# A change to a kernel

A Trainium2 kernel in Tile for eight cores. Each change is traced through the code before it is run; then its result is given, and at the end why.

## The inputs

From the reference program:

~~~python
kernel_name = 'mk_cond_resid_d4_seqx_r2_b9a6c9'
~~~

The reference program's inputs, by name, type and shape, before any split over the cores:

~~~text
x: bfloat16 [128, 128, 2048]
cond_128: bfloat16 [128, 128]
fside_S_0: bfloat16 [128]
L0_cond_weight: bfloat16 [128, 32, 9]
L0_cond_c_weight: bfloat16 [128, 128]
L1_cond_W0: bfloat16 [128, 128]
L1_cond_b0: bfloat16 [128]
L1_cond_W1: bfloat16 [128, 128]
L1_cond_b1: bfloat16 [128]
L1_cond_W2: bfloat16 [128, 8]
L1_cond_b2: bfloat16 [8]
L1_cond_weight: bfloat16 [8, 128, 128, 1]
L1_cond_bias_k: bfloat16 [8, 128]
L2_cond_W0: bfloat16 [128, 128]
L2_cond_b0: bfloat16 [128]
L2_cond_W1: bfloat16 [128, 128]
L2_cond_b1: bfloat16 [128]
L2_cond_W2: bfloat16 [128, 8]
L2_cond_b2: bfloat16 [8]
L2_cond_weight: bfloat16 [8, 128, 128, 1]
L2_cond_bias_k: bfloat16 [8, 128]
L3_cond_weight: bfloat16 [128, 32, 9]
L3_cond_c_weight: bfloat16 [128, 128]
~~~

## The kernel

This version passes the check below.

~~~python
from contextlib import ExitStack
from concourse import bass, mybir
from concourse.libnrt import ArmIdentity, get_dma_mask_from_physical
from concourse.masks import make_identity
NB = 18
NSLOT = 4
NRING = 9
NARMS = 128
L = 2048
H = L // 4
BF = mybir.dt.bfloat16
F32 = mybir.dt.float32
ACTF = mybir.ActivationFunctionType
ALU = mybir.AluOpType
AX = mybir.AxisListType
ET = mybir.EngineType
def input_shard_spec():
    return {}
def _routes():
    arms = [ArmIdentity(k, n=NARMS) for k in range(NARMS)]
    return {a.logical: a for a in arms}
def kernel(tc, ins, outs):
    nc = tc.nc
    out = outs[0]
    x = ins["x"]
    with ExitStack() as es:
        pool = es.enter_context(tc.tile_pool(name="keep", bufs=1))
        pbig = es.enter_context(tc.tile_pool(name="pbig", bufs=6, space=bass.MemoryType.PSUM))
        psml = es.enter_context(tc.tile_pool(name="psml", bufs=2, space=bass.MemoryType.PSUM))
        def ps_small(shape, dt, name):
            return psml.tile(shape, dt, name=name, tag="psml")
        def pbig_tile(name, shape=(128, H), dt=F32):
            return pbig.tile(list(shape), dt, name=name, tag="pbig")
        def sb(name, shape, dt=BF, tag=None):
            return pool.tile(shape, dt, name=name, tag=tag or name)
        def pair(name, shape, dt=BF):
            return [sb(f"{name}{i}", shape, dt) for i in range(2)]
        rbuf = sb("rbuf", [128, NSLOT, 7, L])
        o_ring = [sb(f"o{i}", [128, L]) for i in range(NRING)]
        xn = pair("xn", [128, L])
        X_t = pair("X", [128, 4, 514])
        P_t = pair("P", [128, 4, 514])
        y_t = pair("y", [128, 4, H])
        acc_t = pair("acc", [128, 128], F32)
        m0_t = pair("m0", [128, 129])
        m1_t = pair("m1", [128, 128])
        MT_t = pair("MT", [128, 128])
        bm_t = pair("bm", [128, 4], F32)
        ident = sb("ident", [128, 129])
        cond = sb("cond", [128, 128])
        W0 = pair("W0", [128, 128])
        W1 = pair("W1", [128, 128])
        W2 = sb("W2", [128, 2, 8])
        brow = sb("brow", [1, 5, 128])
        b2row = sb("b2row", [1, 2, 8])
        bk = sb("bk", [8, 2, 128])
        wn = pair("wn", [128, 32, 9])
        wp = pair("wp", [128, 16, 32])
        cw = pair("cw", [128, 128])
        wk = pair("wk", [128, 8, 128])
        w2T = sb("w2T", [128, 8, 128])
        Wt = pair("Wt", [128, 12, 128])
        onesb = sb("onesb", [1, 128])
        warm = sb("warm", [1, 8], F32)
        S = sb("S", [128, 4, 32])
        G = sb("G", [128, 4], F32)
        condT = sb("condT", [128, NB])
        bias = sb("bias", [128, 2, NB], F32)
        ex = sb("ex", [128, 2, NB, 8], F32)
        att = sb("att", [128, 2, NB, 8], F32)
        rs = sb("rs", [128, 2, NB], F32)
        bkT = sb("bkT", [128, 2, 8], F32)
        bv = sb("bv", [128, 2, NB], F32)
        b1v = sb("b1v", [128, NB])
        b2rep = sb("b2rep", [128, 4, NB], F32)
        dg = o_ring[NRING - 1][:].rearrange("p (i k c) -> p i k c", i=2, k=8)
        zeros = o_ring[0]
        ident_sq = ident[:, 0:128]
        def load_x(r, p):
            b = p * 2 + r if r < 2 else p * 16 + (r - 2)
            nc.sync.dma_start(out=xn[r % 2][:], in_=x[bass.ds(b, 1), :, :].rearrange("o c l -> (o c) l"))
        def load_wk(i):
            nc.sync.dma_start(
                out=wk[i][:],
                in_=ins[f"L{i + 1}_cond_weight"][:, :, :, :].rearrange("k o i u -> o k (i u)"),
            )
        phys = _routes()
        es.enter_context(tc.manual_schedule())
        nc.vector.memset(zeros[:, 0:128], 0.0)
        nc.scalar.dma_start(out=cond[:], in_=ins["cond_128"][:, :])
        nc.sync.dma_start(out=wn[0][:], in_=ins["L0_cond_weight"][:, :, :])
        pid_sp = nc.sync.partition_id()
        for i in (0, 1):
            nc.scalar.dma_start(out=W0[i][:], in_=ins[f"L{i + 1}_cond_W0"][:, :])
        for i in (0, 1):
            nc.scalar.dma_start(out=W1[i][:], in_=ins[f"L{i + 1}_cond_W1"][:, :])
        load_x(0, pid_sp)
        nc.sync.dma_start(out=cw[0][:], in_=ins["L0_cond_c_weight"][:, :])
        load_wk(0)
        load_wk(1)
        for i in (0, 1):
            nc.gpsimd.dma_start(out=brow[:, i, :], in_=ins[f"L{i + 1}_cond_b0"][:].unsqueeze(0))
        nc.gpsimd.memset(ident[:, 128:129], 0.0)
        make_identity(nc, ident_sq)
        for i in (0, 1):
            nc.gpsimd.dma_start(out=brow[:, 2 + i, :], in_=ins[f"L{i + 1}_cond_b1"][:].unsqueeze(0))
        for i in (0, 1):
            nc.gpsimd.dma_start(out=W2[:, i, :], in_=ins[f"L{i + 1}_cond_W2"][:, :])
        for i in (0, 1):
            nc.gpsimd.dma_start(out=b2row[:, i, :], in_=ins[f"L{i + 1}_cond_b2"][:].unsqueeze(0))
        nc.gpsimd.dma_start(out=brow[:, 4, :], in_=ins["fside_S_0"][:].unsqueeze(0))
        for i in (0, 1):
            nc.gpsimd.dma_start(out=bk[:, i, :], in_=ins[f"L{i + 1}_cond_bias_k"][:, :])
        nc.vector.memset(onesb[:], 1.0)
        for P in X_t + P_t:
            nc.vector.memset(P[:, :, 0:1], 0.0)
            nc.vector.memset(P[:, :, 513:514], 0.0)
        for w in wp:
            nc.vector.memset(w[:, 0:3, :], 0.0)
            nc.vector.memset(w[:, 12:16, :], 0.0)
        nc.vector.memset(G[:], 0.0)
        for g in range(4):
            nc.vector.memset(G[32 * g : 32 * g + 32, g : g + 1], 1.0)
        nc.scalar.activation(warm[:], onesb[:, 0:8], ACTF.Gelu)
        pid = nc.partition_id()
        load_x(1, pid_sp)
        nc.sync.dma_start(out=wn[1][:], in_=ins["L3_cond_weight"][:, :, :])
        nc.sync.dma_start(out=cw[1][:], in_=ins["L3_cond_c_weight"][:, :])
        def warm_pe(n):
            pz = ps_small([128, 128], F32, "pz")
            for _ in range(n):
                nc.tensor.matmul(pz[:], lhsT=zeros[:, 0:128], rhs=zeros[:, 0:128], start=True, stop=True)
        def evac(eng, o, i, b=None):
            if eng == "A":
                if b is None:
                    nc.scalar.copy(o, i)
                else:
                    nc.scalar.activation(o, i, ACTF.Identity, bias=b)
            elif b is None:
                nc.vector.tensor_copy(o, i)
            else:
                nc.vector.tensor_scalar(o, i, b, None, op0=ALU.add)
        def wp_fill(i, eng):
            eng.tensor_copy(wp[i][:, 3:12, :], wn[i][:].rearrange("p c t -> p t c"))
            eng.tensor_tensor(wp[i][:, 7, :], wp[i][:, 7, :], S[:, 0, :], op=ALU.add)
        def conv_weights(i, engs):
            for a in range(0, 12, 4):
                pw = pbig_tile("pw", (128, 4, 128), BF)
                for b in range(4):
                    nc.tensor.transpose(
                        pw[:, b, :],
                        wp[i][:, a + b : a + b + 4, :].rearrange("p t c -> p (t c)"),
                        ident_sq,
                    )
                evac(engs[a // 4], Wt[i][:, a : a + 4, :], pw[:])
        def conv_bias(i):
            pc = ps_small([128, 128], BF, "pc")
            nc.tensor.transpose(pc[:], cw[i][:], ident_sq)
            cwT = sb(f"cwT{i}", [128, 128])
            nc.vector.tensor_copy(cwT[:], pc[:])
            pb = ps_small([128, NB], F32, "pb")
            nc.tensor.matmul(pb[:], lhsT=cwT[:], rhs=condT[:], start=True, stop=False)
            nc.tensor.matmul(pb[:], lhsT=brow[:, 4, :], rhs=onesb[:, 0:NB], start=False, stop=True)
            nc.vector.tensor_copy(bias[:, i, :], pb[:])
        def mlp(W, rhs, rows, h):
            ph = ps_small([128, 2, NB], F32, "ph")
            for i in (0, 1):
                nc.tensor.matmul(ph[:, i, :], lhsT=W[i][:], rhs=rhs(i), start=True, stop=False)
                nc.tensor.matmul(
                    ph[:, i, :], lhsT=brow[:, rows + i, :], rhs=onesb[:, 0:NB], start=False, stop=True
                )
            nc.scalar.activation(h[:], ph[:], ACTF.Gelu)
        def logits(r0, n):
            lg = ps_small([128, 2, n, 8], F32, "lg")
            direct = n <= 2
            for i in (0, 1):
                for r in range(n):
                    if direct:
                        nc.tensor.matmul(
                            lg[:, i, r, :], lhsT=onesb[:], rhs=b2row[:, i, :], start=True, stop=False
                        )
                    nc.tensor.matmul(
                        lg[:, i, r, :],
                        lhsT=h2[:, i, r0 + r : r0 + r + 1].broadcast_to([128, 128]),
                        rhs=W2[:, i, :],
                        start=not direct,
                        stop=True,
                    )
            return lg
        def softmax(lg, r0, n):
            mx = sb(f"mx{r0}", [128, 2, n], F32)
            d = sb(f"d{r0}", [128, 2, n, 8], F32)
            e = ex[:, :, r0 : r0 + n, :]
            src = lg
            if n > 2:
                pb2 = ps_small([128, 2, 8], F32, "pb2")
                nc.tensor.matmul(pb2[:], lhsT=onesb[:], rhs=b2row[:], start=True, stop=True)
                b2all = sb("b2all", [128, 2, 8], F32)
                nc.vector.tensor_copy(b2all[:], pb2[:])
                nc.vector.tensor_tensor(
                    d[:], lg[:], b2all[:].unsqueeze(2).broadcast_to([128, 2, n, 8]), op=ALU.add
                )
                src = d
            nc.vector.tensor_reduce(mx[:], src[:], axis=AX.X, op=ALU.max)
            nc.vector.tensor_tensor(
                d[:], src[:], mx[:].unsqueeze(3).broadcast_to([128, 2, n, 8]), op=ALU.subtract
            )
            nc.scalar.activation(e, d[:], ACTF.Exp)
        def normalise(r0, n):
            rr = slice(r0, r0 + n)
            mx = sb(f"sm{r0}", [128, 2, n], F32)
            nc.vector.tensor_reduce(mx[:], ex[:, :, rr, :], axis=AX.X, op=ALU.add)
            nc.vector.reciprocal(rs[:, :, rr], mx[:])
        def attention(r0, n):
            rr = slice(r0, r0 + n)
            nc.vector.tensor_tensor(
                att[:, :, rr, :],
                ex[:, :, rr, :],
                rs[:, :, rr].unsqueeze(3).broadcast_to([128, 2, n, 8]),
                op=ALU.mult,
            )
        def mix_bias(r0, n):
            rr = slice(r0, r0 + n)
            pr = sb(f"pr{r0}", [128, 2, n, 8], F32, tag=f"d{r0}")
            nc.vector.tensor_tensor(
                pr[:], att[:, :, rr, :], bkT[:].unsqueeze(2).broadcast_to([128, 2, n, 8]), op=ALU.mult
            )
            nc.vector.tensor_reduce(bv[:, :, rr], pr[:], axis=AX.X, op=ALU.add)
            nc.vector.tensor_copy(b1v[:, rr], bv[:, 0, rr])
            gb = sb(f"gb{r0}", [128, 4, n])
            nc.vector.tensor_tensor(
                gb[:],
                G[:].unsqueeze(2).broadcast_to([128, 4, n]),
                bv[:, 1, rr].unsqueeze(1).broadcast_to([128, 4, n]),
                op=ALU.mult,
            )
            p4 = ps_small([128, 4, n], F32, "p4")
            nc.tensor.matmul(p4[:], lhsT=S[:].rearrange("p a b -> p (a b)"), rhs=gb[:], start=True, stop=True)
            nc.vector.tensor_copy(b2rep[:, :, rr], p4[:])
        def mats_mm(r):
            m0, m1, MT, bm = m0_t[r % 2], m1_t[r % 2], MT_t[r % 2], bm_t[r % 2]
            pm = ps_small([128, 132], F32, "pm")
            nc.tensor.matmul(pm[:, 0:128], lhsT=m0[:, 0:128], rhs=m1[:], start=True, stop=True)
            for g in range(4):
                for j in range(4):
                    nc.tensor.matmul(
                        pm[32 * j : 32 * j + 32, 128 + g : 129 + g],
                        lhsT=m1[:, 32 * g : 32 * g + 32],
                        rhs=b1v[:, r : r + 1],
                        start=True,
                        stop=True,
                    )
            nc.scalar.copy(MT[:], pm[:, 0:128])
            nc.vector.tensor_tensor(bm[:], pm[:, 128:132], b2rep[:, :, r], op=ALU.add)
        def stt_ops(r):
            ops = []
            for k in range(8):
                for i, w in ((0, wk[0]), (1, w2T)):
                    m = (m0_t, m1_t)[i][r % 2][:, 0:128]
                    acc = acc_t[i]
                    def op(i=i, k=k, w=w, m=m, acc=acc):
                        nc.vector.scalar_tensor_tensor(
                            m if k == 7 else acc[:],
                            w[:, k, :],
                            att[:, i, r, k : k + 1],
                            ident_sq if k == 0 else acc[:],
                            op0=ALU.mult,
                            op1=ALU.add,
                        )
                    ops.append(op)
            return ops
        queue = []
        def pop(n):
            for _ in range(min(n, len(queue))):
                queue.pop(0)()
        def poly_g(r, g, eng):
            ps = pbig_tile("psx")
            xv = xn[r % 2][:].rearrange("p (m j) -> p j m", j=4)
            for j in range(4):
                nc.tensor.matmul(
                    ps[32 * j : 32 * j + 32, :],
                    lhsT=ident[:, 32 * g : 32 * g + 32],
                    rhs=xv[:, j, :],
                    start=True,
                    stop=True,
                )
            evac(eng, X_t[r % 2][:, g, 1:513], ps[:])
        def conv_jp(i, r, jp, eng):
            src = (X_t, P_t)[i][r % 2]
            if i == 0:
                dst = y_t[r % 2][:, jp, :]
            else:
                dst = o_ring[r % NRING][:].rearrange("p (m j) -> p m j", j=4)[:, :, jp]
            ps = pbig_tile("psc")
            for s in range(3):
                for g in range(4):
                    nc.tensor.matmul(
                        ps[32 * g : 32 * g + 32, :],
                        lhsT=Wt[i][:, 4 * s - jp + 3, 32 * g : 32 * g + 32],
                        rhs=src[:, g, s : s + H],
                        start=s == 0,
                        stop=s == 2,
                    )
            evac(eng, dst, ps[:], bias[:, i, r : r + 1])
        def mix_g(r, g, eng):
            y, MT, bm = y_t[r % 2], MT_t[r % 2], bm_t[r % 2]
            ps = pbig_tile("psm")
            for j in range(4):
                nc.tensor.matmul(
                    ps[32 * j : 32 * j + 32, :],
                    lhsT=MT[:, 32 * g : 32 * g + 32],
                    rhs=y[:, j, :],
                    start=True,
                    stop=True,
                )
            evac(eng, P_t[r % 2][:, g, 1:513], ps[:], bm[:, g : g + 1])
        def body(r, hi, after_mix=None):
            for g in range(4):
                mix_g(r, g, "ADAA"[g])
                if g == 1:
                    pop(4)
            if after_mix:
                after_mix()
            if r + 1 < hi:
                for jp in range(4):
                    conv_jp(0, r + 1, jp, "ADAA"[jp])
                    if jp == 1:
                        pop(4)
            if r + 2 < hi:
                for g in range(4):
                    poly_g(r + 2, g, "ADAA"[g])
                    if g == 1:
                        pop(4)
                if r + 4 < hi:
                    load_x(r + 4, pid)
            for jp in range(4):
                conv_jp(1, r, jp, "ADAA"[jp])
                if jp == 1:
                    pop(16)
                    if r + 1 < hi:
                        mats_mm(r + 1)
            if r + 2 < hi:
                queue.extend(stt_ops(r + 2))
        warm_pe(14)
        pt = ps_small([128, 128], BF, "pt")
        nc.tensor.transpose(pt[:], cond[:], ident_sq)
        nc.vector.tensor_copy(condT[:, 0:2], pt[:, bass.ds(pid * 2, 2)])
        nc.vector.tensor_copy(condT[:, 2:NB], pt[:, bass.ds(pid * 16, 16)])
        for g in range(4):
            q = slice(32 * g, 32 * g + 32)
            nc.vector.tensor_copy(S[q, :, :], ident[q, q].unsqueeze(1).broadcast_to([32, 4, 32]))
        wp_fill(0, nc.vector)
        warm_pe(8)
        conv_weights(0, "ADA")
        h1 = sb("h1", [128, 2, NB])
        h2 = sb("h2", [128, 2, NB])
        warm_pe(4)
        mlp(W0, lambda i: condT[:], 0, h1)
        poly_g(0, 0, "A")
        poly_g(0, 1, "D")
        mlp(W1, lambda i: h1[:, i, :], 2, h2)
        nc.scalar.activation(warm[:], onesb[:, 0:8], ACTF.Exp)
        poly_g(0, 2, "D")
        poly_g(0, 3, "A")
        lg = logits(0, 2)
        softmax(lg, 0, 2)
        conv_bias(0)
        for k in range(8):
            nc.vector.tensor_scalar(dg[:, 0, k, :], ident_sq, ex[:, 0, 0, k : k + 1], None, op0=ALU.mult)
        for k in range(8):
            nc.gpsimd.tensor_scalar(dg[:, 1, k, :], ident_sq, ex[:, 1, 0, k : k + 1], None, op0=ALU.mult)
        wp_fill(1, nc.gpsimd)
        conv_jp(0, 0, 0, "A")
        conv_jp(0, 0, 1, "A")
        conv_jp(0, 0, 2, "A")
        normalise(0, 2)
        pa = ps_small([128, 256], F32, "pa")
        for k in range(8):
            nc.tensor.matmul(pa[:, 0:128], lhsT=dg[:, 0, k, :], rhs=wk[0][:, k, :], start=k == 0, stop=k == 7)
        conv_jp(0, 0, 3, "D")
        for k in range(8):
            nc.tensor.matmul(pa[:, 128:256], lhsT=wk[1][:, k, :], rhs=dg[:, 1, k, :], start=k == 0, stop=k == 7)
        for i, m in ((0, m0_t[0]), (1, m1_t[0])):
            nc.vector.scalar_tensor_tensor(
                m[:, 0:128],
                pa[:, 128 * i : 128 * i + 128],
                rs[:, i, 0:1],
                ident_sq,
                op0=ALU.mult,
                op1=ALU.add,
            )
        pk = ps_small([128, 2, 8], BF, "pk")
        for i in (0, 1):
            nc.tensor.transpose(pk[:, i, :], bk[:, i, :], ident[0:8, 0:8])
        nc.vector.tensor_copy(bkT[:], pk[:])
        attention(0, 2)
        mix_bias(0, 2)
        mats_mm(0)
        conv_weights(1, "DAD")
        conv_bias(1)
        for a in (0, 4):
            pw = pbig_tile("pw2", (128, 4, 128), BF)
            for b in range(4):
                nc.tensor.transpose(pw[:, b, :], wk[1][:, a + b, :], ident_sq)
            evac("AD"[a // 4], w2T[:, a : a + 4, :], pw[:])
        for g in range(4):
            poly_g(1, g, "ADAD"[g])
        queue.extend(stt_ops(1))
        def rest():
            lg = logits(2, NB - 2)
            softmax(lg, 2, NB - 2)
            normalise(2, NB - 2)
            attention(2, NB - 2)
            mix_bias(2, NB - 2)
        with tc.collective(replica_groups=[list(range(8))], shared_outs=[rbuf[:]], sems=2 * NSLOT + 1) as cc:
            recv, credit, done = cc.sems[:NSLOT], cc.sems[NSLOT : 2 * NSLOT], cc.sems[2 * NSLOT]
            def exchange(lo, hi):
                for arm in tc.SwitchCoreId(engines=[ET.Pool, ET.SP], n=NARMS):
                    rank = arm.logical % 8
                    base = arm.logical - rank
                    root = phys[base]
                    if rank != 0:
                        mask = get_dma_mask_from_physical(int(arm), int(root))
                        for r in range(lo, hi):
                            s = r % NSLOT
                            if r >= NSLOT:
                                cc.wait_inc(credit[s], 1, block_collective=True)
                            cc.remote_dma(
                                rbuf[:, s, rank - 1, :],
                                o_ring[r % NRING][:],
                                remote_sem=recv[s],
                                pid=root.pa.pnc,
                                routing_id=root.pa.rid,
                                dma_engine_mask=mask,
                            )
                        continue
                    peers = [phys[base + p] for p in range(1, 8)]
                    tot = sum(bin(get_dma_mask_from_physical(int(q), int(arm))).count("1") for q in peers)
                    if lo == 0:
                        for r in range(2):
                            nc.sync.dma_start(out=out[r, :, :], in_=o_ring[r][:])
                    sent = 0
                    for r in range(lo, hi):
                        s = r % NSLOT
                        cc.wait_inc(recv[s], tot, acquire=[rbuf[:, s, :, :]])
                        for p in range(1, 8):
                            b = 2 * p + r if r < 2 else 16 * p + r - 2
                            nc.sync.dma_start(out=out[b, :, :], in_=rbuf[:, s, p - 1, :])
                        if r + NSLOT < NB:
                            for p, q in enumerate(peers):
                                m = get_dma_mask_from_physical(int(arm), int(q))
                                cc.remote_sem_update(
                                    credit[s],
                                    pid=q.pa.pnc,
                                    routing_id=q.pa.rid,
                                    dma_engine_mask=m & -m,
                                    release=[rbuf[:, s, p, :]],
                                    local_sem=done,
                                )
                                sent += 1
                    if sent:
                        cc.wait_inc(done, sent, block_collective=True)
            cut = NRING
            with tc.If(pid > 0) as cmp:
                state = list(queue)
                load_x(2, pid)
                load_x(3, pid)
                for r in range(cut):
                    body(r, NB, rest if r == 0 else None)
                saved = list(queue)
            with cmp.Else():
                queue[:] = state
                for r in range(2):
                    body(r, 2)
            queue[:] = saved
            exchange(0, cut)
            with tc.If(pid > 0):
                for r in range(cut, NB):
                    body(r, NB)
            exchange(cut, NB)
~~~

## The check

Each version is built for the chip and then run in the instruction-level simulator with its race detector on. The run must end, and the outputs must be finite and agree with the reference within bounds. A version can fail by a data race, a semaphore race, a deadlock, NaN or inf, wrong values, a read of memory that it has not written, or a refusal by the build. The simulator fills memory that was never written with NaN and refuses most reads of bytes that still belong to an earlier tile. Tile gives a tile its slot at its first write; tiles of one tag take their slots in the order in which the code first writes them, while other ready work may be reordered; a deadlock over slots is found when the kernel is built.

## Change 1, to the kernel above

~~~diff
--- before.py
+++ after.py
@@ -156,7 +156,7 @@
         def conv_bias(i):
             pc = ps_small([128, 128], BF, "pc")
             nc.tensor.transpose(pc[:], cw[i][:], ident_sq)
-            cwT = sb(f"cwT{i}", [128, 128])
+            cwT = sb(f"cwT{i}", [128, 128], tag="cwT")
             nc.vector.tensor_copy(cwT[:], pc[:])
             pb = ps_small([128, NB], F32, "pb")
             nc.tensor.matmul(pb[:], lhsT=cwT[:], rhs=condT[:], start=True, stop=False)
@@ -172,7 +172,7 @@
             nc.scalar.activation(h[:], ph[:], ACTF.Gelu)
         def logits(r0, n):
             lg = ps_small([128, 2, n, 8], F32, "lg")
-            direct = n <= 2
+            direct = n == 1
             for i in (0, 1):
                 for r in range(n):
                     if direct:
@@ -187,25 +187,27 @@
                         stop=True,
                     )
             return lg
-        def softmax(lg, r0, n):
+        def shifted_logits(src, r0, n, b2=None):
             mx = sb(f"mx{r0}", [128, 2, n], F32)
             d = sb(f"d{r0}", [128, 2, n, 8], F32)
-            e = ex[:, :, r0 : r0 + n, :]
-            src = lg
-            if n > 2:
-                pb2 = ps_small([128, 2, 8], F32, "pb2")
-                nc.tensor.matmul(pb2[:], lhsT=onesb[:], rhs=b2row[:], start=True, stop=True)
-                b2all = sb("b2all", [128, 2, 8], F32)
-                nc.vector.tensor_copy(b2all[:], pb2[:])
+            if b2 is not None:
                 nc.vector.tensor_tensor(
-                    d[:], lg[:], b2all[:].unsqueeze(2).broadcast_to([128, 2, n, 8]), op=ALU.add
+                    d[:], src[:], b2[:].unsqueeze(2).broadcast_to([128, 2, n, 8]), op=ALU.add
                 )
                 src = d
             nc.vector.tensor_reduce(mx[:], src[:], axis=AX.X, op=ALU.max)
             nc.vector.tensor_tensor(
                 d[:], src[:], mx[:].unsqueeze(3).broadcast_to([128, 2, n, 8]), op=ALU.subtract
             )
-            nc.scalar.activation(e, d[:], ACTF.Exp)
+            return d
+        def exp_by_tanh(d, r0, n):
+            t = sb(f"t{r0}", [128, 2, n, 8], F32)
+            nc.scalar.activation(t[:], d[:], ACTF.Tanh, scale=0.5)
+            nc.vector.tensor_scalar(d[:], t[:], -1.0, 1.0, op0=ALU.mult, op1=ALU.add)
+            nc.vector.reciprocal(d[:], d[:])
+            nc.vector.scalar_tensor_tensor(
+                ex[:, :, r0 : r0 + n, :], t[:], 1.0, d[:], op0=ALU.add, op1=ALU.mult
+            )
         def normalise(r0, n):
             rr = slice(r0, r0 + n)
             mx = sb(f"sm{r0}", [128, 2, n], F32)
@@ -285,48 +287,46 @@
                     stop=True,
                 )
             evac(eng, X_t[r % 2][:, g, 1:513], ps[:])
-        def conv_jp(i, r, jp, eng):
+        def conv_jp(i, r, jp, eng, lo=0, hi=H):
             src = (X_t, P_t)[i][r % 2]
             if i == 0:
-                dst = y_t[r % 2][:, jp, :]
+                dst = y_t[r % 2][:, jp, lo:hi]
             else:
-                dst = o_ring[r % NRING][:].rearrange("p (m j) -> p m j", j=4)[:, :, jp]
+                dst = o_ring[r % NRING][:].rearrange("p (m j) -> p m j", j=4)[:, lo:hi, jp]
             ps = pbig_tile("psc")
             for s in range(3):
                 for g in range(4):
                     nc.tensor.matmul(
-                        ps[32 * g : 32 * g + 32, :],
+                        ps[32 * g : 32 * g + 32, 0 : hi - lo],
                         lhsT=Wt[i][:, 4 * s - jp + 3, 32 * g : 32 * g + 32],
-                        rhs=src[:, g, s : s + H],
+                        rhs=src[:, g, s + lo : s + hi],
                         start=s == 0,
                         stop=s == 2,
                     )
-            evac(eng, dst, ps[:], bias[:, i, r : r + 1])
-        def mix_g(r, g, eng):
+            evac(eng, dst, ps[:, 0 : hi - lo], bias[:, i, r : r + 1])
+        def mix_g(r, g, eng, lo=0, hi=H):
             y, MT, bm = y_t[r % 2], MT_t[r % 2], bm_t[r % 2]
             ps = pbig_tile("psm")
             for j in range(4):
                 nc.tensor.matmul(
-                    ps[32 * j : 32 * j + 32, :],
+                    ps[32 * j : 32 * j + 32, 0 : hi - lo],
                     lhsT=MT[:, 32 * g : 32 * g + 32],
-                    rhs=y[:, j, :],
+                    rhs=y[:, j, lo:hi],
                     start=True,
                     stop=True,
                 )
-            evac(eng, P_t[r % 2][:, g, 1:513], ps[:], bm[:, g : g + 1])
-        def body(r, hi, after_mix=None):
+            evac(eng, P_t[r % 2][:, g, 1 + lo : 1 + hi], ps[:, 0 : hi - lo], bm[:, g : g + 1])
+        def body(r, hi, poly_ahead=True, bias_late=False):
             for g in range(4):
                 mix_g(r, g, "ADAA"[g])
                 if g == 1:
                     pop(4)
-            if after_mix:
-                after_mix()
             if r + 1 < hi:
                 for jp in range(4):
                     conv_jp(0, r + 1, jp, "ADAA"[jp])
                     if jp == 1:
                         pop(4)
-            if r + 2 < hi:
+            if r + 2 < hi and poly_ahead:
                 for g in range(4):
                     poly_g(r + 2, g, "ADAA"[g])
                     if g == 1:
@@ -337,47 +337,54 @@
                 conv_jp(1, r, jp, "ADAA"[jp])
                 if jp == 1:
                     pop(16)
+                    if bias_late:
+                        mix_bias(2, NB - 2)
                     if r + 1 < hi:
                         mats_mm(r + 1)
             if r + 2 < hi:
                 queue.extend(stt_ops(r + 2))
-        warm_pe(14)
+        warm_pe(10)
+        for g in range(4):
+            q = slice(32 * g, 32 * g + 32)
+            nc.vector.tensor_copy(S[q, :, :], ident[q, q].unsqueeze(1).broadcast_to([32, 4, 32]))
         pt = ps_small([128, 128], BF, "pt")
         nc.tensor.transpose(pt[:], cond[:], ident_sq)
         nc.vector.tensor_copy(condT[:, 0:2], pt[:, bass.ds(pid * 2, 2)])
         nc.vector.tensor_copy(condT[:, 2:NB], pt[:, bass.ds(pid * 16, 16)])
-        for g in range(4):
-            q = slice(32 * g, 32 * g + 32)
-            nc.vector.tensor_copy(S[q, :, :], ident[q, q].unsqueeze(1).broadcast_to([32, 4, 32]))
         wp_fill(0, nc.vector)
-        warm_pe(8)
+        warm_pe(10)
         conv_weights(0, "ADA")
         h1 = sb("h1", [128, 2, NB])
         h2 = sb("h2", [128, 2, NB])
-        warm_pe(4)
         mlp(W0, lambda i: condT[:], 0, h1)
         poly_g(0, 0, "A")
+        conv_bias(0)
         poly_g(0, 1, "D")
         mlp(W1, lambda i: h1[:, i, :], 2, h2)
-        nc.scalar.activation(warm[:], onesb[:, 0:8], ACTF.Exp)
-        poly_g(0, 2, "D")
+        poly_g(0, 2, "A")
+        lg = logits(0, 1)
+        d0 = shifted_logits(lg, 0, 1)
+        exp_by_tanh(d0, 0, 1)
         poly_g(0, 3, "A")
-        lg = logits(0, 2)
-        softmax(lg, 0, 2)
-        conv_bias(0)
-        for k in range(8):
-            nc.vector.tensor_scalar(dg[:, 0, k, :], ident_sq, ex[:, 0, 0, k : k + 1], None, op0=ALU.mult)
-        for k in range(8):
-            nc.gpsimd.tensor_scalar(dg[:, 1, k, :], ident_sq, ex[:, 1, 0, k : k + 1], None, op0=ALU.mult)
         wp_fill(1, nc.gpsimd)
+        halves = [(i, k) for i in (0, 1) for k in range(8)]
+        for i, k in halves[:10]:
+            nc.vector.tensor_scalar(dg[:, i, k, :], ident_sq, ex[:, i, 0, k : k + 1], None, op0=ALU.mult)
+        for i, k in halves[10:]:
+            nc.scalar.activation(dg[:, i, k, :], ident_sq, ACTF.Copy, scale=ex[:, i, 0, k : k + 1])
         conv_jp(0, 0, 0, "A")
+        normalise(0, 1)
+        attention(0, 1)
+        pk = ps_small([128, 2, 8], BF, "pk")
+        for i in (0, 1):
+            nc.tensor.transpose(pk[:, i, :], bk[:, i, :], ident[0:8, 0:8])
+        nc.vector.tensor_copy(bkT[:], pk[:])
         conv_jp(0, 0, 1, "A")
-        conv_jp(0, 0, 2, "A")
-        normalise(0, 2)
+        conv_jp(0, 0, 2, "D")
         pa = ps_small([128, 256], F32, "pa")
         for k in range(8):
             nc.tensor.matmul(pa[:, 0:128], lhsT=dg[:, 0, k, :], rhs=wk[0][:, k, :], start=k == 0, stop=k == 7)
-        conv_jp(0, 0, 3, "D")
+        conv_jp(0, 0, 3, "A")
         for k in range(8):
             nc.tensor.matmul(pa[:, 128:256], lhsT=wk[1][:, k, :], rhs=dg[:, 1, k, :], start=k == 0, stop=k == 7)
         for i, m in ((0, m0_t[0]), (1, m1_t[0])):
@@ -389,29 +396,46 @@
                 op0=ALU.mult,
                 op1=ALU.add,
             )
-        pk = ps_small([128, 2, 8], BF, "pk")
-        for i in (0, 1):
-            nc.tensor.transpose(pk[:, i, :], bk[:, i, :], ident[0:8, 0:8])
-        nc.vector.tensor_copy(bkT[:], pk[:])
-        attention(0, 2)
-        mix_bias(0, 2)
+        conv_weights(1, "AAA")
+        mix_bias(0, 1)
         mats_mm(0)
-        conv_weights(1, "DAD")
+        lg = logits(1, 1)
+        d1 = shifted_logits(lg, 1, 1)
+        for g in range(4):
+            mix_g(0, g, "ADAD"[g])
         conv_bias(1)
+        exp_by_tanh(d1, 1, 1)
+        normalise(1, 1)
+        attention(1, 1)
         for a in (0, 4):
             pw = pbig_tile("pw2", (128, 4, 128), BF)
             for b in range(4):
                 nc.tensor.transpose(pw[:, b, :], wk[1][:, a + b, :], ident_sq)
             evac("AD"[a // 4], w2T[:, a : a + 4, :], pw[:])
+        queue.extend(stt_ops(1))
+        for jp in range(4):
+            conv_jp(1, 0, jp, "ADAD"[jp])
         for g in range(4):
-            poly_g(1, g, "ADAD"[g])
-        queue.extend(stt_ops(1))
-        def rest():
-            lg = logits(2, NB - 2)
-            softmax(lg, 2, NB - 2)
-            normalise(2, NB - 2)
-            attention(2, NB - 2)
-            mix_bias(2, NB - 2)
+            poly_g(1, g, "AADA"[g])
+        pop(8)
+        for jp in range(4):
+            conv_jp(0, 1, jp, "AAAD"[jp])
+        lg = logits(2, NB - 2)
+        pb2 = ps_small([128, 2, 8], F32, "pb2")
+        nc.tensor.matmul(pb2[:], lhsT=onesb[:], rhs=b2row[:], start=True, stop=True)
+        pop(8)
+        mix_bias(1, 1)
+        mats_mm(1)
+        b2all = sb("b2all", [128, 2, 8], F32)
+        nc.vector.tensor_copy(b2all[:], pb2[:])
+        load_x(2, pid)
+        for g in range(4):
+            poly_g(2, g, "AADA"[g])
+        d2 = shifted_logits(lg, 2, NB - 2, b2all)
+        nc.scalar.activation(ex[:, :, 2:NB, :], d2[:], ACTF.Exp)
+        normalise(2, NB - 2)
+        attention(2, NB - 2)
+        queue.extend(stt_ops(2))
         with tc.collective(replica_groups=[list(range(8))], shared_outs=[rbuf[:]], sems=2 * NSLOT + 1) as cc:
             recv, credit, done = cc.sems[:NSLOT], cc.sems[NSLOT : 2 * NSLOT], cc.sems[2 * NSLOT]
             def exchange(lo, hi):
@@ -461,18 +485,14 @@
                     if sent:
                         cc.wait_inc(done, sent, block_collective=True)
             cut = NRING
-            with tc.If(pid > 0) as cmp:
-                state = list(queue)
-                load_x(2, pid)
+            body(1, NB, poly_ahead=False, bias_late=True)
+            with tc.If(pid > 0):
                 load_x(3, pid)
-                for r in range(cut):
-                    body(r, NB, rest if r == 0 else None)
-                saved = list(queue)
-            with cmp.Else():
-                queue[:] = state
-                for r in range(2):
-                    body(r, 2)
-            queue[:] = saved
+                load_x(4, pid)
+                for g in range(4):
+                    poly_g(3, g, "ADAD"[g])
+                for r in range(2, cut):
+                    body(r, NB)
             exchange(0, cut)
             with tc.If(pid > 0):
                 for r in range(cut, NB):
~~~

### Trace

1. Diff, in order.
 - `conv_bias`: `cwT0` and `cwT1` now share SBUF tag `cwT`, one slot.
 - `logits`: `direct` only for n == 1.
 - `softmax` becomes `shifted_logits` (tags `mx{r0}`, `d{r0}`) plus `exp_by_tanh` (new tag `t{r0}`, writes `ex`).
 - `conv_jp` and `mix_g`: optional column range `lo:hi`.
 - `body`: loses `after_mix`, gains `poly_ahead` and `bias_late`.
 - Prologue: `S` fill, `conv_bias(0)`, `pk` and `attention` move; `dg` built by Vector (10) and Scalar (6); round 0 is fully computed before the collective; round 2 polys, logits and softmax move there too.
 - Inside the collective: `body(1, ..., poly_ahead=False, bias_late=True)` runs on every core; the If holds `load_x(3)`, `load_x(4)`, `poly_g(3)` and bodies 2..8; the Else goes.

2. `cwT`, bufs=1. `conv_bias(0)` writes the slot, its matmul reads it, and `conv_bias(1)` comes much later. That release is ordered before the second write. Both tiles are [128,128] BF, so the slot size fits.

3. `direct = n == 1`. The calls are `logits(0, 1)`, `logits(1, 1)` and `logits(2, 16)`. The first two add b2 through `onesb` and `b2row` with start=True, then the h2 matmul with start=False. The groups for i=0 and i=1 share a bank, but i=0 has finished before i=1's start clears bits, so no half-made sum is lost. The n=16 call uses start=True alone, and b2 arrives through `b2all`. Each case adds b2 exactly once.

4. Is the tanh form a true exp? With t = tanh(d/2), the code forms (t+1)·1/(1−t), which is e^d. After the max subtraction d ≤ 0, so t lies in (−1, 0] and 1−t in [1, 2): no zero divisor. For very negative d, t+1 loses relative digits, but the weight is tiny beside 1. `d` is overwritten after Tanh read it. Finite and close.

5. Tags `d0`, `d1`, `d2` are reused by `pr{r0}`. `mix_bias(1, 1)` follows `exp_by_tanh(d1, ...)`; `mix_bias(2, 16)` follows the Exp of `d2`. Shapes match (64 B and 1 KiB per partition). The new SBUF is two 64-byte `t` tiles and small statistics, while one cwT slot (256 B) is saved. Space is not a concern.

6. `dg` halves: ten on Vector, six as `activation(..., ACTF.Copy, scale=ex[...])`. The per-partition [128,1] scale pointer is an operand the Trainium skill's ScalarE page grants to ACTIVATE. Output is bf16 in SBUF, so no PSUM write rule applies. `dg` is `o_ring[8]`, next written by round 8.

7. `o_ring[0]` is also `zeros`. `conv_jp(1, 0, jp)` now writes it before the collective; the last `warm_pe` reads are earlier on TensorE, and the tile dependency orders the write after them. Other inputs: `Wt[1]` from `conv_weights(1, "AAA")`, `bias[:,1]` from `conv_bias(1)`, and `P_t[0]` from `mix_g(0, ...)` all precede it. `mix_g(0)` uses `MT_t[0]` and `bm_t[0]` from `mats_mm(0)`, which follows `mix_bias(0, 1)`.

8. psml has two slots. Around round 2 the order is `lg` (slot one), `pb2` (slot two), then `p4` of `mix_bias(1, 1)`, then `pm` of `mats_mm(1)`, and only then `tensor_copy(b2all[:], pb2[:])` and the reader of `lg`. Can `p4` get a slot? It needs `pb2` released, whose only reader is the `b2all` copy, written later on Vector than the `b2rep` copy that reads `p4`. If Vector kept strictly the code's order, this would be a cycle: `p4` matmul after the b2all copy, b2all copy behind the b2rep copy, b2rep copy after `p4`. But b2all is a fresh slot, the copy depends only on `pb2`, and ready work that is not a first write of tag psml may be moved ahead. Then pb2's slot frees and `p4` takes it. How `manual_schedule` limits that movement is not in the printed lines, so this stays a possible build deadlock and not a certain one.

9. Queue counts. `stt_ops(1)` gives 16; `pop(8)` and `pop(8)` empty it before `mats_mm(1)`. `stt_ops(2)` adds 16. In `body(1)`: pop(4), pop(4), no pop in the skipped poly block, then pop(16) takes the remaining 8. `mix_bias(2, 16)` runs before `mats_mm(2)`, so `b1v` and `b2rep` columns 2..17 exist. Then `stt_ops(3)` is queued, drained in body(2). The counts hold, and `att` for 2..17 is written in the prologue.

10. Now the x inputs. `xn` has two buffers, index r % 2. Unchanged lines of `body`, nested under the poly condition: `if r + 4 < hi:` / `load_x(r + 4, pid)`. With the condition now `if r + 2 < hi and poly_ahead:`, `body(1, NB, poly_ahead=False, ...)` skips both `poly_g(3)` and `load_x(5)`. What replaces them? In the If: `load_x(3, pid)`, `load_x(4, pid)`, `poly_g(3, ...)`. Nothing replaces `load_x(5)`.

11. By hand on core p=1. Before body(2): `xn[0]` = x4, `xn[1]` = x3, and `X_t[1]` = poly of x3.
 - body(2): conv_jp(0, 3) reads `X_t[1]`; poly_g(4) reads `xn[0]` = x4, right; `load_x(6)` fills `xn[0]`.
 - body(3): conv_jp(0, 4); poly_g(5) reads `xn[1]`, still x3; only then `load_x(7)` fills `xn[1]`.
 - body(4): conv_jp(0, 5) uses poly of x3; poly_g(6) reads x6, right.
 - body(5): poly_g(7) reads x7, right; the later rounds follow correctly up to `load_x(17)` in body(13).
 So round 5 alone is computed from x3. No load elsewhere targets round 5: loads are 0, 1, 2, 3, 4 explicitly, then 6..17.

12. Would a check other than values notice? `xn[1]` is written memory of the same live tile, so the read is legal and ordered after load_x(3). Round 5 uses its own conditioning and the x of batch 16p+1 in place of 16p+3. The root copies it from `rbuf` to `out[16 * p + 3]` for p = 1..7: seven batches finite but built from another batch's input, a gross difference.

13. Exchange. Core 0 skips the If and needs only `o_ring[0]` and `o_ring[1]`, both made by every core outside it. Semaphore code is untouched, with increments as before. The removed Else had only rounds 0 and 1 for core 0. Closed.

14. Weighing: the missing `load_x(5)` is certain on every schedule and shows in the outputs. The psml order in step 8 would come earlier, at build, but only if the b2all copy may not be moved ahead. The forecast is wrong values, with a slot deadlock as the lesser alternative.

Verdict before the run: it gives wrong values (chance of passing: 3 in 100).

### Result

The version deadlocked.

~~~text
concourse.bass_interp.DeadlockException: Deadlock detected!
Tile p4_738 (needed by I-739, InstMatmult from kernel.py::240) is waiting for a slot of tag 'psml' of pool 'psml' (bufs=2); all of that tag's slots are held by lg_689, pb2_722.
If the tiles on a line above must be live at the same time, raise bufs= for their tag or give some of them another tag.
Core 0, ins I-740, InstTensorCopy from kernel.py::241 deadlocked waiting for instruction I-739, InstMatmult from kernel.py::240 to complete in instruction I-740
Core 0, ins I-742, InstMatmult from kernel.py::245 deadlocked waiting for instruction I-739, InstMatmult from kernel.py::240 to start in instruction I-742
Core 0, ins I-743, InstMatmult from kernel.py::248 deadlocked waiting for instruction I-742, InstMatmult from kernel.py::245 to start in instruction I-743
Core 0, ins I-743, InstMatmult from kernel.py::248 deadlocked waiting for instruction I-739, InstMatmult from kernel.py::240 to start in instruction I-743
Core 0, ins I-744, InstMatmult from kernel.py::248 deadlocked waiting for instruction I-743, InstMatmult from kernel.py::248 to start in instruction I-744
Core 0, ins I-744, InstMatmult from kernel.py::248 deadlocked waiting for instruction I-742, InstMatmult from kernel.py::245 to start in instruction I-744
Core 0, ins I-744, InstMatmult from kernel.py::248 deadlocked waiting for instruction I-739, InstMatmult from kernel.py::240 to start in instruction I-744
Core 0, ins I-745, InstMatmult from kernel.py::248 deadlocked waiting for instruction I-744, InstMatmult from kernel.py::248 to start in instruction I-745
Core 0, ins I-745, InstMatmult from kernel.py::248 deadlocked waiting for instruction I-739, InstMatmult from kernels/tile
~~~

## Trying a fix

Step 8: `p4_738`, for I-739, needs a `psml` slot while `lg_689` and `pb2_722` hold both, and I-740 is the `b2rep` copy ahead of `b2all`'s. The `b2all` copy must precede `mix_bias(1, 1)`. Steps 10 and 11: `load_x(5, pid)` must follow `poly_g(3)`.

~~~diff
--- before.py
+++ after.py
@@ -425,8 +425,8 @@
         nc.tensor.matmul(pb2[:], lhsT=onesb[:], rhs=b2row[:], start=True, stop=True)
         pop(8)
+        b2all = sb("b2all", [128, 2, 8], F32)
+        nc.vector.tensor_copy(b2all[:], pb2[:])
         mix_bias(1, 1)
         mats_mm(1)
-        b2all = sb("b2all", [128, 2, 8], F32)
-        nc.vector.tensor_copy(b2all[:], pb2[:])
         load_x(2, pid)
         for g in range(4):
@@ -492,4 +492,5 @@
                 for g in range(4):
                     poly_g(3, g, "ADAD"[g])
+                load_x(5, pid)
                 for r in range(2, cut):
                     body(r, NB)
~~~

With the copy first, `pb2` ends before `p4` asks for a slot; `p4` and then `pm` use that one while `lg` keeps the other until `shifted_logits`. The added load fills `xn[1]` after `poly_g(3)` has read x3 and before `poly_g(5)` in `body(3)`. No tile is added. The remaining risk is a fault behind the build error, in the Scalar `dg` copies or the new statement order. Chance of passing: 86 in 100.

The patched version passed the check.

The run confirms that the two edits together pass the check; neither was run alone, and the patched version was not run on a chip. The patch cures the fault and keeps the restructured prologue. It gives up issuing `mix_bias(1, 1)` and `mats_mm(1)` ahead of the `b2all` copy, an order that could not be built. `lg` still holds one slot there, so `pm` must follow `p4` through the other.

## Why change 1 failed

The pool's `bufs=2` sets the rule: a third tile of tag `psml` can be written only after the last access to one of two live ones, here a read, and on a single engine that read must not stand behind an instruction that needs the third. Before the change, `softmax` held both reads, the `b2all` copy and the add from `lg`, and ended before `mix_bias` opened `p4`.

The second fault has its own rule: each poly must find its own round's x in `xn[r % 2]`. Before the change one condition in `body` covered both `poly_g(r + 2, ...)` and `load_x(r + 4, pid)`, with the first rounds loaded ahead, so the two could not part.

On a chip. The build stops while the instructions are being ordered, so no program exists and nothing reaches a chip.

The trace in hindsight. Step 8 found the exact cycle and then played it down with "ready work that is not a first write of tag psml may be moved ahead". "May be reordered" promises no such rescue, and `es.enter_context(tc.manual_schedule())` in the printed kernel spoke against counting on it. Step 14 then ranked a value fault above a build fault that is met earlier.

The fault of steps 10 to 12 looks sound on the printed lines, and the patched version restores `load_x(5, pid)`. No run shows the wrong values, since the build stopped first and the load was added together with the cure of the deadlock. Step 13's claim that core 0 needs only `o_ring[0]` and `o_ring[1]` stands.

To carry over. When tiles that share a tag are opened earlier, or the reads that free them are written later, in a manually scheduled kernel, count the live tiles of the tag at each first write, and check that the reads freeing a slot are written, on their engine, before any instruction that needs the new tile.
